# Second attention layer, last head group: which slots of the engine orders carry the early transposes for the next FFN phase

A Trainium2 kernel in raw Bass, reviewed for correctness before it was run.

## The reference

~~~python
import numpy as np
import jax
import jax.numpy as jnp
def _softmax(x, axis=-1):
    return jax.nn.softmax(x, axis=axis)
def _gelu(x):
    return jax.nn.gelu(x, approximate=True)
def _silu(x):
    return jax.nn.silu(x)
def _sigmoid(x):
    return jax.nn.sigmoid(x)
def _layernorm(x, axis=-1, eps=1e-05):
    m = jnp.mean(x, axis=axis, keepdims=True)
    v = jnp.var(x, axis=axis, keepdims=True)
    return (x - m) / jnp.sqrt(v + eps)
def _scatter_add(tgt, idx, src, axis=0):
    return tgt.at[idx].add(src)
def _segment_sum(src, seg, n):
    return jax.ops.segment_sum(src, seg, n)
kernel_name = 'mk_macaron_d2_jaxref_r8_5182d2'
def setup_inputs(seed: int=0):
    np.random.seed(seed)
    _w = jnp.asarray
    def _L0_attn_setup():
        import jax, jax.numpy as jnp
        import numpy as np
        import math
        NUM_HEADS = 16
        ROPE_BASE = 10000.0
        def _rope_cos_sin(seq_len, head_dim, dtype):
            half = head_dim // 2
            inv_freq = 1.0 / ROPE_BASE ** (jnp.arange(0, head_dim, 2, dtype=jnp.float32) / head_dim)
            t = jnp.arange(seq_len, dtype=jnp.float32)
            freqs = jnp.einsum('i,j->ij', t, inv_freq)
            cos = jnp.cos(freqs).astype(dtype)[None, None]
            sin = jnp.sin(freqs).astype(dtype)[None, None]
            return (cos, sin)
        def _apply_rope(x, cos, sin):
            half = x.shape[-1] // 2
            x1, x2 = (x[..., :half], x[..., half:])
            return jnp.concatenate([x1 * cos - x2 * sin, x2 * cos + x1 * sin], axis=-1)
        key = jax.random.key(seed)
        ks = jax.random.split(key, 5)
        B, S, H = (2, 256, 256)
        scale = 1.0 / math.sqrt(H)
        return {'hidden_states': jax.random.normal(ks[0], (B, S, H), dtype=jnp.float32), 'Wq': jax.random.normal(ks[1], (H, H), dtype=jnp.float32) * scale, 'Wk': jax.random.normal(ks[2], (H, H), dtype=jnp.float32) * scale, 'Wv': jax.random.normal(ks[3], (H, H), dtype=jnp.float32) * scale, 'Wo': jax.random.normal(ks[4], (H, H), dtype=jnp.float32) * scale}
    _L0_attn_in = _L0_attn_setup()
    def _L0_ffn_setup():
        import jax, jax.numpy as jnp
        import numpy as np
        L, N, E, H, K = (256, 8, 256, 1024, 8)
        key = jax.random.key(seed)
        ks = jax.random.split(key, 6)
        return {'x': jax.random.normal(ks[0], (L, N, E), dtype=jnp.float32), 'proj1': jax.random.normal(ks[1], (H, E), dtype=jnp.float32) * 0.02, 'proj1_bias': jax.random.normal(ks[2], (H,), dtype=jnp.float32) * 0.02, 'proj2': jax.random.normal(ks[3], (E, H), dtype=jnp.float32) * 0.02, 'proj2_bias': jax.random.normal(ks[4], (E,), dtype=jnp.float32) * 0.02, 'gate_w': jax.random.normal(ks[5], (E, K), dtype=jnp.float32)}
    _L0_ffn_in = _L0_ffn_setup()
    def _L1_attn_setup():
        import jax, jax.numpy as jnp
        import numpy as np
        B, S, HID = (2, 256, 256)
        NH, NKV, HD = (16, 4, 128)
        KV_DIM = NKV * HD
        key = jax.random.key(seed)
        ks = jax.random.split(key, 7)
        sc = 0.02
        return {'hidden_states': jax.random.normal(ks[0], (B, S, HID), dtype=jnp.float32), 'Wq': jax.random.normal(ks[1], (NH * HD, HID), dtype=jnp.float32) * sc, 'Wk': jax.random.normal(ks[2], (KV_DIM, HID), dtype=jnp.float32) * sc, 'Wv': jax.random.normal(ks[3], (KV_DIM, HID), dtype=jnp.float32) * sc, 'Wo': jax.random.normal(ks[4], (HID, NH * HD), dtype=jnp.float32) * sc, 'bo': jnp.zeros((HID,), dtype=jnp.float32)}
    _L1_attn_in = _L1_attn_setup()
    def _L1_ffn_setup():
        import jax, jax.numpy as jnp
        import numpy as np
        N_BLOCKS = 6
        DIM = 256
        HIDDEN = 4 * DIM
        LN_EPS = 1e-05
        W_SCALE = 0.02
        def _block(x, w1, b1, w2, b2):
            h = jax.nn.gelu(jnp.einsum('bsd,hd->bsh', x, w1) + b1, approximate=False)
            return jnp.einsum('bsh,dh->bsd', h, w2) + b2 + x
        def _layernorm(x, g, b):
            mu = jnp.mean(x, axis=-1, keepdims=True)
            var = jnp.mean(jnp.square(x - mu), axis=-1, keepdims=True)
            return (x - mu) * jax.lax.rsqrt(var + LN_EPS) * g + b
        key = jax.random.key(seed)
        ks = jax.random.split(key, 4)
        x = jax.random.normal(ks[0], (4, 256, DIM), dtype=jnp.float32)
        W1 = jax.random.normal(ks[1], (N_BLOCKS, HIDDEN, DIM), dtype=jnp.float32) * W_SCALE
        B1 = jnp.zeros((N_BLOCKS, HIDDEN), dtype=jnp.float32)
        W2 = jax.random.normal(ks[2], (N_BLOCKS, DIM, HIDDEN), dtype=jnp.float32) * W_SCALE
        B2 = jnp.zeros((N_BLOCKS, DIM), dtype=jnp.float32)
        LN_G = jnp.ones((N_BLOCKS - 1, DIM), dtype=jnp.float32)
        LN_B = jnp.zeros((N_BLOCKS - 1, DIM), dtype=jnp.float32)
        return {'x': x, 'W1': W1, 'B1': B1, 'W2': W2, 'B2': B2, 'LN_G': LN_G, 'LN_B': LN_B}
    _L1_ffn_in = _L1_ffn_setup()
    _d = {'L0_attn_hidden_states': _L0_attn_in['hidden_states'], 'L0_attn_Wq': _L0_attn_in['Wq'], 'L0_attn_Wk': _L0_attn_in['Wk'], 'L0_attn_Wv': _L0_attn_in['Wv'], 'L0_attn_Wo': _L0_attn_in['Wo'], 'L0_ffn_proj1': _L0_ffn_in['proj1'], 'L0_ffn_proj1_bias': _L0_ffn_in['proj1_bias'], 'L0_ffn_proj2': _L0_ffn_in['proj2'], 'L0_ffn_proj2_bias': _L0_ffn_in['proj2_bias'], 'L0_ffn_gate_w': _L0_ffn_in['gate_w'], 'L1_attn_Wq': _L1_attn_in['Wq'], 'L1_attn_Wk': _L1_attn_in['Wk'], 'L1_attn_Wv': _L1_attn_in['Wv'], 'L1_attn_Wo': _L1_attn_in['Wo'], 'L1_attn_bo': _L1_attn_in['bo'], 'L1_ffn_W1': _L1_ffn_in['W1'], 'L1_ffn_B1': _L1_ffn_in['B1'], 'L1_ffn_W2': _L1_ffn_in['W2'], 'L1_ffn_B2': _L1_ffn_in['B2'], 'L1_ffn_LN_G': _L1_ffn_in['LN_G'], 'L1_ffn_LN_B': _L1_ffn_in['LN_B']}
    _x0 = _d['L0_attn_hidden_states']
    _d['L0_attn_hidden_states'] = jax.random.normal(jax.random.fold_in(jax.random.key(seed), 1), (2, 1024, 256), dtype=_x0.dtype)
    del _x0
    return _d
def reference(L0_attn_hidden_states, L0_attn_Wq, L0_attn_Wk, L0_attn_Wv, L0_attn_Wo, L0_ffn_proj1, L0_ffn_proj1_bias, L0_ffn_proj2, L0_ffn_proj2_bias, L0_ffn_gate_w, L1_attn_Wq, L1_attn_Wk, L1_attn_Wv, L1_attn_Wo, L1_attn_bo, L1_ffn_W1, L1_ffn_B1, L1_ffn_W2, L1_ffn_B2, L1_ffn_LN_G, L1_ffn_LN_B):
    def _L0_attn_ref(hidden_states, Wq, Wk, Wv, Wo):
        import jax, jax.numpy as jnp
        import numpy as np
        import math
        NUM_HEADS = 16
        ROPE_BASE = 10000.0
        def _rope_cos_sin(seq_len, head_dim, dtype):
            half = head_dim // 2
            inv_freq = 1.0 / ROPE_BASE ** (jnp.arange(0, head_dim, 2, dtype=jnp.float32) / head_dim)
            t = jnp.arange(seq_len, dtype=jnp.float32)
            freqs = jnp.einsum('i,j->ij', t, inv_freq)
            cos = jnp.cos(freqs).astype(dtype)[None, None]
            sin = jnp.sin(freqs).astype(dtype)[None, None]
            return (cos, sin)
        def _apply_rope(x, cos, sin):
            half = x.shape[-1] // 2
            x1, x2 = (x[..., :half], x[..., half:])
            return jnp.concatenate([x1 * cos - x2 * sin, x2 * cos + x1 * sin], axis=-1)
        B, S, H = hidden_states.shape
        nh = NUM_HEADS
        hd = H // nh
        def proj(W):
            y = jnp.einsum('bsh,oh->bso', hidden_states, W)
            return y.reshape(B, S, nh, hd).transpose(0, 2, 1, 3)
        q, k, v = (proj(Wq), proj(Wk), proj(Wv))
        cos, sin = _rope_cos_sin(S, hd, hidden_states.dtype)
        q = _apply_rope(q, cos, sin)
        k = _apply_rope(k, cos, sin)
        scores = jnp.einsum('bhqd,bhkd->bhqk', q, k) / math.sqrt(hd)
        causal = jnp.triu(jnp.full((S, S), -jnp.inf, dtype=scores.dtype), k=1)
        scores = scores + causal[None, None]
        probs = jax.nn.softmax(scores, axis=-1)
        ctx = jnp.einsum('bhqk,bhkd->bhqd', probs, v)
        ctx = ctx.transpose(0, 2, 1, 3).reshape(B, S, H)
        out = jnp.einsum('bsh,oh->bso', ctx, Wo)
        return out
    def _L0_ffn_ref(x, proj1, proj1_bias, proj2, proj2_bias, gate_w):
        import jax, jax.numpy as jnp
        import numpy as np
        L, N, E, H, K = (256, 8, 256, 1024, 8)
        dst = jnp.argmax(jnp.einsum('lne,ek->lnk', x, gate_w), axis=-1)
        h = jax.nn.gelu(jnp.einsum('lne,he->lnh', x, proj1) + proj1_bias, approximate=False)
        out = jnp.einsum('lnh,eh->lne', h, proj2) + proj2_bias
        del dst
        return out
    def _L1_attn_ref(hidden_states, Wq, Wk, Wv, Wo, bo):
        import jax, jax.numpy as jnp
        import numpy as np
        B, S, HID = (2, 256, 256)
        NH, NKV, HD = (16, 4, 128)
        KV_DIM = NKV * HD
        b, s, _ = hidden_states.shape
        q = (hidden_states @ Wq.T).reshape(b, s, NH, HD).transpose(0, 2, 1, 3)
        k = (hidden_states @ Wk.T).reshape(b, s, NKV, HD).transpose(0, 2, 1, 3)
        v = (hidden_states @ Wv.T).reshape(b, s, NKV, HD).transpose(0, 2, 1, 3)
        g = NH // NKV
        k_rep = jnp.repeat(k, g, axis=1)
        v_rep = jnp.repeat(v, g, axis=1)
        qf = q.astype(jnp.float32)
        kf = k_rep.astype(jnp.float32)
        scores = jnp.einsum('bhqd,bhkd->bhqk', qf, kf)
        causal = jnp.tril(jnp.ones((s, s), dtype=bool))[None, None]
        neg = jnp.finfo(scores.dtype).min
        scores = jnp.where(causal, scores, neg)
        attn = jax.nn.softmax(scores, axis=-1).astype(v.dtype)
        out = jnp.einsum('bhqk,bhkd->bhqd', attn, v_rep)
        out = out.transpose(0, 2, 1, 3).reshape(b, s, NH * HD)
        return out @ Wo.T + bo
    def _L1_ffn_ref(x, W1, B1, W2, B2, LN_G, LN_B):
        import jax, jax.numpy as jnp
        import numpy as np
        N_BLOCKS = 6
        DIM = 256
        HIDDEN = 4 * DIM
        LN_EPS = 1e-05
        W_SCALE = 0.02
        def _block(x, w1, b1, w2, b2):
            h = jax.nn.gelu(jnp.einsum('bsd,hd->bsh', x, w1) + b1, approximate=False)
            return jnp.einsum('bsh,dh->bsd', h, w2) + b2 + x
        def _layernorm(x, g, b):
            mu = jnp.mean(x, axis=-1, keepdims=True)
            var = jnp.mean(jnp.square(x - mu), axis=-1, keepdims=True)
            return (x - mu) * jax.lax.rsqrt(var + LN_EPS) * g + b
        for i in range(N_BLOCKS):
            x = _block(x, W1[i], B1[i], W2[i], B2[i])
            if i < N_BLOCKS - 1:
                x = _layernorm(x, LN_G[i], LN_B[i])
        return x
    x = L0_attn_hidden_states
    x = x + 0.5 * _L0_ffn_ref(_layernorm(x, axis=-1), L0_ffn_proj1, L0_ffn_proj1_bias, L0_ffn_proj2, L0_ffn_proj2_bias, L0_ffn_gate_w)
    x = x + _L0_attn_ref(_layernorm(x, axis=-1), L0_attn_Wq, L0_attn_Wk, L0_attn_Wv, L0_attn_Wo)
    x = x + 0.5 * _L0_ffn_ref(_layernorm(x, axis=-1), L0_ffn_proj1, L0_ffn_proj1_bias, L0_ffn_proj2, L0_ffn_proj2_bias, L0_ffn_gate_w)
    x = x + 0.5 * _L1_ffn_ref(_layernorm(x, axis=-1), L1_ffn_W1, L1_ffn_B1, L1_ffn_W2, L1_ffn_B2, L1_ffn_LN_G, L1_ffn_LN_B)
    x = x + _L1_attn_ref(_layernorm(x, axis=-1), L1_attn_Wq, L1_attn_Wk, L1_attn_Wv, L1_attn_Wo, L1_attn_bo)
    x = x + 0.5 * _L1_ffn_ref(_layernorm(x, axis=-1), L1_ffn_W1, L1_ffn_B1, L1_ffn_W2, L1_ffn_B2, L1_ffn_LN_G, L1_ffn_LN_B)
    return x
_drawn_inputs = setup_inputs
def setup_inputs(seed=0):
    import zlib
    import numpy as np
    out = dict(_drawn_inputs(seed))
    spreads = {'L1_attn_bo': (0.0, 0.1),
     'L1_ffn_B1': (0.0, 0.1),
     'L1_ffn_B2': (0.0, 0.1),
     'L1_ffn_LN_G': (1.0, 0.2),
     'L1_ffn_LN_B': (0.0, 0.1)}
    factors = {'L0_ffn_proj1_bias': 7.437}
    for name, (base, spread) in spreads.items():
        noise = np.random.default_rng([zlib.crc32(name.encode()), seed]).standard_normal(out[name].shape)
        drawn = base * np.exp(spread * noise) if base else spread * noise
        out[name] = jnp.asarray(drawn.astype(out[name].dtype))
    for name, factor in factors.items():
        out[name] = (out[name] * factor).astype(out[name].dtype)
    return out
~~~

## The kernel before

This version passed the check below.

Parts that the change does not touch are left out, as marked.

~~~python
from contextlib import ExitStack
import concourse.bass as bass
import numpy as np
from concourse import mybir
from concourse.alu_op_type import AluOpType as ALU
PART = 128
BATCH, SEQ, DIM = 2, 1024, 256
TOKENS = BATCH * SEQ
HIDDEN = 1024
BLOCKS = 6
CHUNK = 512
CHUNKS = TOKENS // CHUNK
TILES = TOKENS // PART
TPC = CHUNK // PART
KD = DIM // PART
HT = HIDDEN // PART
EPS = 1e-5
HEADS = 16
HD0 = DIM // HEADS
HD1 = 128
KV1 = 4
GROUP = 4
GROUPS = BATCH * HEADS // GROUP
QT = SEQ // PART
ROPE_BASE = 10000.0
MASKED = -1e30
RSQRT_GUESS = 0x5F3759DF
# ... lines 28 to 31 left out
FFN_BLOCKS = (1, 1, BLOCKS, BLOCKS)
PHASES = len(FFN_BLOCKS)
PT_SLOTS = 4
STEPS = 2 * 2 * PART + PART // 2
HROW = PART // 2
VW = HD0 + 1
V_W = 4 * KD * DIM
P_STEPS = 3
STACK = 3 * HD0
LAG = 3
def P_AT(qt):
    return PART * qt * (qt + 1) // 2
PARTS = ((1, 0), (0, 1), (0, 0))
PRE = (0, 1, 3)
def build(nc, a):
    f32, f32r, i32, bf16 = mybir.dt.float32, mybir.dt.float32r, mybir.dt.int32, mybir.dt.bfloat16
    ACT = mybir.ActivationFunctionType
    AX = mybir.AxisListType
    ctx = ExitStack()
    with ctx:
        def sb(name, shape, dt=f32, stack=ctx):
            return stack.enter_context(nc.sbuf_tensor(name, shape, dt))
        def sem(name):
            return ctx.enter_context(nc.semaphore(name))
# ... lines 56 to 130 left out
        V_F = (v_first, v_second)
        PT0 = [pT0_first[:, n, :, :] for n in range(P_STEPS - 1)] + [pT0_last[:, :, :]]
        xT_QK = [tuple(xT[:, part, :, b * SEQ:(b + 1) * SEQ] for part in range(2)) for b in range(BATCH)]
        QK = [(q_xb[:, :, :], k_xb[:, :, :]), xT_QK[0], (q_own[:, :, :], k_own[:, :, :]), xT_QK[1]]
        qk_dram = nc.dram_tensor("qk_dram", (2, DIM, 2, TOKENS), f32, kind="Internal").ap()
        ps = ctx.enter_context(nc.psum_tensor("ps", [PART, 8, CHUNK], f32))
        HPS, YPS, TPS = 0, 4, 6
# ... lines 138 to 211 left out
        EARLY = 2
        BEGUN = (1, 3)
# ... lines 214 to 227 left out
        def walk(p, engine, step):
            def at(blk, c, par, kind):
                return p.g0 + CHUNKS * blk + c, p.s0 + CHUNKS * blk + c, c, blk, par, kind
            def block_steps(blk, par, kind, before):
                prev = None
                if before:
                    prev = at(blk - 1, CHUNKS - 1, 1 - par, before)
                elif p.k == 2:
                    prev = tail(phase(1))
                step(at(blk, 0, par, kind), prev)
                if p.pre and isinstance(blk, int) and blk == 0:
                    for c in range(1, CHUNKS):
                        step(at(blk, c, par, kind), at(blk, c - 1, par, kind))
# ... lines 241 to 243 left out
            par0, last = p.n0 % 2, p.blocks - 1
            block_steps(0, par0, p.last if last == 0 else "inner", None)
            if p.blocks > 1:
                with engine.Fori(0, (p.blocks - 2) // 2) as i:
# ... lines 248 to 250 left out
        def owner(p, at):
            return phase(1) if p.k == 2 and isinstance(at[0], int) and at[0] < p.g0 else p
        def first_block(p, at):
            return p.pre and isinstance(at[3], int) and at[3] == 0
        def tail(p):
            return (p.g0 + CHUNKS * p.blocks - 1, p.s0 + CHUNKS * p.blocks - 1, CHUNKS - 1,
                    p.blocks - 1, (p.n0 + p.blocks - 1) % 2, p.last)
        def positive(v):
            return not isinstance(v, int) or v > 0
        def wait(e, semaphore, v):
            if positive(v):
                e.wait_ge(semaphore, v)
        def wait_apart(e, *waits):
            for _, v in waits:
                if not isinstance(v, int):
                    e.compute_val(v)
            e.wait_ge(tab_ready, 1)
# ... lines 268 to 287 left out
        def pe_step(pe, p, at, prev):
# ... lines 289 to 314 left out
            for j in range(HT):
# ... lines 316 to 320 left out
                if j >= LAG:
                    pe_second(pe, at, j - LAG)
                elif prev is not None:
                    pe_second(pe, prev, HT - LAG + j)
                if opening and c == 1 and j == LAG:
# ... lines 326 to 328 left out
            if opening and c == 0:
                pe_transpose_chunk(pe, p.s0 - 2)
            if prev is not None and prev[5] != "final":
                pe_transpose_chunk(pe, prev[1])
        def pe_second(pe, at, j):
# ... lines 334 to 363 left out
        def act_step(act, p, at, prev):
# ... lines 365 to 374 left out
            for j in range(HT + 1):
# ... lines 376 to 385 left out
                if first_block(p, at) and (c, j) in ((0, HT), (1, 5)):
                    act_affine(act, p.s0 - EARLY + c, EARLY + c, 0)
                if j == HT and prev is not None and prev[5] != "final":
                    act_affine(act, prev[1], prev[2], prev[3] + 1 if prev[5] == "inner" else 0)
        NORM_LINKS = 14
        def dve_take(dve, p, at):
# ... lines 392 to 410 left out
            if kind != "inner":
                nc.vector.scalar_tensor_tensor(x[:, tiles, :], rb[:], 0.5, x[:, tiles, :], ALU.mult, ALU.add)\
                    .then_inc(x_updated, 1)
                wait_apart(dve, (x_updated, CHUNKS * p.k + c + 1))
        def dve_norm(dve, s, c, inner, xb_made, before, chunks=1, early=None, first=False):
            n = [0]
            def link(ins):
# ... lines 418 to 425 left out
            def src(t):
                return rb[:, t, :] if inner else x[:, bass.ds(c * TPC + t, 1), :]
            def statistics(chunk=None):
                for t in range(tiles) if chunk is None else range(chunk * TPC, (chunk + 1) * TPC):
                    last = nc.vector.bn_stats(stats[:, t, :], src(t))
                if chunk in (None, chunks - 1):
                    link(last)
            def variance():
                for t in range(tiles):
                    last = nc.vector.bn_aggr(mv[:, t, :], stats[:, t, :])
                link(last)
                link(nc.vector.tensor_scalar(var[:, 0:tiles], mv[:, 0:tiles, 1], EPS, None, ALU.add))
                link(nc.vector.tensor_scalar(nt[:, 0:tiles].bitcast(i32), var[:, 0:tiles].bitcast(i32), 1, None,
                                             ALU.logical_shift_right))
                link(nc.vector.tensor_scalar(rstd[:, 0:tiles].bitcast(i32), nt[:, 0:tiles].bitcast(i32), -1.0,
# ... lines 441 to 447 left out
            def apply(chunk):
                assert n[0] == NORM_LINKS
                if not early:
                    wait(dve, tr_ready, s + chunk)
                elif chunk:
                    dve.wait_ge(*early)
                if not isinstance(xb_made, int) or xb_made > 0:
                    wait(dve, xb_ready, xb_made + chunk)
                for t in range(TPC):
# ... lines 457 to 472 left out
        def dve_step(dve, p, at, prev):
# ... lines 474 to 479 left out
            if opening and c < 2:
                if c == 0:
                    late_norm[:] = dve_first_norms(dve) if p.k == 0 else dve_late_norm(dve, p)
                late = late_norm[:-1] if c == 0 else late_norm[-1:]
            if prev is not None and prev[5] != "final":
                of = owner(p, prev)
                parts = dve_norm(dve, prev[1], prev[2], prev[5] == "inner", xb_before(of, prev),
# ... lines 487 to 492 left out
            for j in range(HT):
# ... lines 494 to 505 left out
                if j == 4 and splits_next(p, kind):
                    dve_split(dve, p, at)
                if j == 1 and prev is not None:
                    dve_take(dve, owner(p, prev), prev)
                if 2 <= j < 6:
# ... lines 511 to 513 left out
                if opening and (c, j) == (1, 5):
                    dve_low_input(dve, p.s0 - 1, EARLY + 1)
            assert not parts and not late
            if opening and c == 0:
                dve_low_input(dve, p.s0 - 2, EARLY)
            if prev is not None and prev[5] != "final":
                dve_low_input(dve, prev[1], prev[2])
        late_norm = []
        def dve_first_norms(dve):
            return dve_norm(dve, 1, 1, False, 0, 1, CHUNKS - 1)
        def dve_late_norm(dve, p):
            xb_made = CHUNKS * BLOCKS + EARLY if p.k == 3 else 0
            return dve_norm(dve, p.s0 - EARLY, EARLY, False, xb_made, p.norms0 - 1, EARLY)
        def dve_early_norm(dve, p):
            if p.k == 1:
                return dve_norm(dve, 0, 0, False, 0, p.norms0 - 2, EARLY, (ring_ready, RING.index(("R", 0, 1)) + 1))
            turned = (misc_ready, uses(GROUPS - 1, "n", 1, 1) + 1)
            return dve_norm(dve, 0, 0, False, CHUNKS * BLOCKS, p.norms0 - 2, EARLY, turned)
        def dve_entry(dve, p):
            if p.k != 0:
                return
            dve.wait_ge(x_loaded[0], 16)
            for part in dve_norm(dve, 0, 0, False, 0, 0, first=True):
                part()
            entry_low(dve, nc.vector, p, (0, 1))
            dve_low_input(dve, 0, 0)
            entry_low(dve, nc.vector, p, (2, 3))
            dve.wait_ge(xn_ready, 1)
        def dve_tail(dve, p):
            if p.k == 3:
                dve_take(dve, p, tail(p))
        xb_flat = xb[:, :, :].rearrange("p t e -> p (t e)")
        xb_raw = xb_flat.rearrange("p (h n) -> p h n", h=2)
        def pool_residual(pool, c):
            nc.gpsimd.tensor_tensor(xb[:, bass.ds(c * TPC, TPC), :], xn[:], rows[:, B2_1:B2_1 + 1, :]
                                    .broadcast_to([PART, TPC, DIM]), ALU.add).then_inc(xb_ready, 1)
        def pool_xb(pool, s, c, blk, scaled):
            wait_apart(pool, (xn_ready, s + 1))
            tiles = bass.ds(c * TPC, TPC)
            def row(r):
                return rows[:, bass.ds(r, 1), :].broadcast_to([PART, TPC, DIM])
            if blk is None:
                pool_residual(pool, c)
            else:
                nc.gpsimd.tensor_tensor(xb[:, tiles, :], xn[:], row(GAIN + blk), ALU.mult)\
                    .then_inc(xb_scaled, 1)
                wait_apart(pool, (xb_scaled, scaled + 1))
                nc.gpsimd.tensor_tensor(xb[:, tiles, :], xb[:, tiles, :], row(B2_1 + 1 + blk), ALU.add)\
                    .then_inc(xb_ready, 1)
        def quarter(buffer, q):
            return buffer[:, q // 2, q % 2 * HIDDEN:(q % 2 + 1) * HIDDEN]
        def entry_raw(p):
            return wraw if p.k == 3 else xb_raw
        def entry_high(act, p, quarters=range(4)):
            if p.k == 0 and quarters[0] == 0:
                act.wait_ge(w_first, 16)
            else:
                act.wait_ge(w_loaded, 16 * (p.n0 + 1))
            for q in quarters:
                nc.scalar.activation(quarter(w[p.n0 % 2][:, 0], q), quarter(entry_raw(p), q), ACT.Copy)\
                    .then_inc(w_high, 1)
        def entry_low(e, engine, p, quarters):
            for q in quarters:
                e.wait_ge(w_high, 4 * p.n0 + q + 1)
                engine.tensor_tensor(quarter(w[p.n0 % 2][:, 1], q), quarter(entry_raw(p), q),
                                     quarter(w[p.n0 % 2][:, 0], q).bitcast(f32), ALU.subtract).then_inc(w_split, 1)
        w_flat = [[w[p][:, part, :, :].rearrange("p h n -> p (h n)") for part in range(2)] for p in range(2)]
        wraw_flat = wraw[:, :, :].rearrange("p h n -> p (h n)")
        def splits_next(p, kind):
            return kind == "inner" or p.k == 1
        def act_split(act, p, at):
            g, s, c, blk, par, kind = at
            n, cols = p.n0 + blk + 1, bass.ds(c * HIDDEN, HIDDEN)
            wait_apart(act, (w_loaded, 16 * (n + 1)), (mm2_done, (n - 1) * (HT * CHUNKS)))
            nc.scalar.activation(w_flat[1 - par][0][:, cols], wraw_flat[:, cols], ACT.Copy).then_inc(w_high, 1)
        def dve_split(dve, p, at):
            g, s, c, blk, par, kind = at
            n, cols = p.n0 + blk + 1, bass.ds(c * HIDDEN, HIDDEN)
            wait_apart(dve, (w_high, 4 * n + c + 1))
            nc.vector.tensor_tensor(w_flat[1 - par][1][:, cols], wraw_flat[:, cols],
                                    w_flat[1 - par][0][:, cols].bitcast(f32), ALU.subtract).then_inc(w_split, 1)
        def pool_post(pool, p, at):
            g, s, c, blk, par, kind = at
            if p.k == 1:
                pool_xb(pool, s, c, None, None)
            elif p.l1 and kind == "inner":
                pool_xb(pool, s, c, blk, CHUNKS * blk + c + (CHUNKS * (BLOCKS - 1) if p.k == 3 else 0))
        def pool_step(pool, p, at, prev):
            g, s, c, blk, par, kind = at
            if prev is not None:
                pool_post(pool, owner(p, prev), prev)
        def xb_before(p, at):
            g, s, c, blk, par, kind = at
            if p.k == 0:
                return 0
            if p.k == 1:
                return c
            if p.k == 2:
                return CHUNKS + CHUNKS * blk + c if kind == "inner" else CHUNKS * BLOCKS
            return CHUNKS * BLOCKS + CHUNKS + CHUNKS * blk + c
        S_PS, AV_PS, MISC_PS = 0, 6, 7
        T_BANKS = (4, 5)
        ORDER = dict(
            pe=("s6 wo3- s7 k0' m0 t2 t3 k1' v0' v1' q0' m1 m2 m3 t4 t5 q1' m4 t6 t7 m5 "
               "s0' s1' wo0 t8 m6 t9 wo1 t10 m7 s2' t11 w0' s3' m8 m9 m10 m11 s4' w1' "
               "s5' t0' t1' wo2"),
            act=("k0 exp6- high2- k1 high3- exp7- q0 c0- high4- high5- q1 high6- high7- exp0 high8- high9- "
               "exp1 high10- w0 high11- exp2 exp3 c1- w1 exp4 high0 exp5 high1"),
            dve=("k0 k1 max7- v0 low2- low3- inv0- v1 inv1- inv2- q0 inv3- c0- low4- low5- "
               "q1 low6- inv4- inv5- max0 low7- wo0- low8- max1 low9- wo1- low10- inv6- "
               "max2 max3 low11- w0 max4 c1- inv7- w1 max5 wo2- low0 max6 wo3- low1"),
        )
        EARLY_AT = (1, 2)
        def in_order(engine, heads, first=0, last=GROUP, closing=None):
            todo = []
            for h in heads:
                for word in ORDER[engine].split():
                    item = word.strip("'-0123456789")
                    head = h + word.count("'") - word.count("-")
                    if item == "k" and closing is not None and head - 1 - closing in EARLY_AT:
                        todo.append(("n", head - 1, 2 * (head - 1 - closing - EARLY_AT[0]) + int(word.strip("'k"))))
                        continue
                    of_group = {"k": 0, "v": 0, "w": 0}.get(item, head % GROUP)
                    if first <= head < last and head % GROUP == of_group:
                        todo.append((item, head, int(word[len(item):].strip("'-"))))
            return todo
        def count_in(engine, items, per_group):
            order = [item for item in in_order(engine, range(-1, 3 * GROUP + 1), 0, 3 * GROUP, 2 * GROUP)
                     if item[0] in items]
            counts = [{(item, h - group * GROUP, k): n - group * per_group
                       for n, (item, h, k) in enumerate(order) if h // GROUP == group} for group in range(3)]
            assert [len(count) for count in counts] == [per_group, per_group, per_group + 2 * EARLY]
            return counts
        def which_group(i1):
            return 1 if not isinstance(i1, int) or 0 < i1 < GROUPS - 1 else 2 * (i1 > 0)
        USES = count_in("pe", ("k", "v", "w", "q", "wo", "n"), A1_MISC)
        HIGHS = count_in("act", ("k", "w", "q", "n"), A1_HIGHS)
        assert USES == count_in("dve", ("k", "v", "w", "q", "wo", "n"), A1_MISC)
        def uses(i1, item, h, n):
            group = i1 + h // GROUP
            return A1_MISC * group + USES[which_group(group)][item, h % GROUP, n]
        def score_banks(qt):
            return (S_PS + qt, 1) if qt < 4 else (S_PS + 2 * (qt % 2), 2)
        def score_view(qt):
            bank, n = score_banks(qt)
            return ps[:, bank:bank + n, :].rearrange("p b n -> p (b n)")[:, 0:(qt + 1) * PART]
        def p_rows(qt):
            whole, at = (p_lo, P_AT(qt)) if qt < 4 else (p_hi, P_AT(qt) - P_AT(4))
            return whole[:, at:at + (qt + 1) * PART]
        BANK_USED = {0: -1, 1: -1, 2: 0, 3: 0, 4: 2, 5: 4, 6: 5, 7: 6}
        def key_tile(m):
            qc, kt = (0, m) if m < 4 else (1, m - 4)
            return qc, kt, max(0, kt - 4 * qc)
        def attention(e, engine, items):
            def run(i1, *span):
                group = [items(e, i1 + over) for over in (-1, 0, 1)]
                ahead = opening_items(e, engine) if isinstance(i1, int) and i1 == 0 else {}
                for item, head, n in in_order(engine, *span):
                    for part in ahead.pop((item, head, n), ()):
                        part()
                    group[head // GROUP + 1][item](head % GROUP, n)
                assert not ahead
            run(0, range(-1, GROUP), 0, 2 * GROUP)
            with e.Fori(1, GROUPS - 1) as i1:
                run(i1, range(GROUP), -1, 2 * GROUP)
            group = [items(e, GROUPS - 1 + over) for over in (-1, 0)]
            closing = closing_items(e, engine)
            for item, head, n in in_order(engine, range(GROUP + 1), -1, GROUP, 0):
                for at in [at for at in closing if at == (item, head, n)]:
                    closing.pop(at)()
                group[head // GROUP + 1][item](head % GROUP, n)
            assert not closing
        def opening_items(e, engine):
            p, at = phase(2), tail(phase(2))
            g, s, c = at[:3]
            if engine == "pe":
                def turned():
                    e.wait_ge(misc_free, uses(0, "w", 0, 1) + 1)
                    pe_transpose_chunk(e, s)
                return {("k", 0, 0): [lambda: pe_second(e, at, HT - 3), lambda: e.wait_ge(aff_done, s)],
                        ("k", 0, 1): [lambda: pe_second(e, at, HT - 2)],
                        ("v", 0, 0): [lambda: pe_second(e, at, HT - 1)],
                        ("t", 0, 0): [lambda: e.wait_ge(y_free, 2 * g + 2)],
                        ("s", 0, 6): [turned],
                        ("m", 0, 0): [lambda: e.wait_ge(aff_done, s + 1)]}
            if engine == "act":
                return {("q", 0, 0): [lambda: nc.scalar.activation(rowsum[:, 0, 0:KD], gT[:, 0:KD], ACT.Exp)],
                        ("exp", 0, 6): [lambda: act_affine(e, s, c, 0)]}
            norm = dve_norm(e, s, c, False, xb_before(p, at), s - p.s0 + p.norms0)
            return {("v", 0, 0): [lambda: dve_take(e, p, at)], ("q", 0, 0): norm[:1], ("q", 0, 1): norm[1:2],
                    ("max", 0, 1): norm[2:3], ("max", 0, 2): norm[3:4], ("max", 0, 3): norm[4:5],
                    ("max", 0, 4): norm[5:], ("max", 0, 7): [lambda: dve_low_input(e, s, c)]}
        def closing_items(e, engine):
            p = phase(3)
            if engine == "act":
                return {("high", 3, 10): lambda: entry_high(e, p, (0, 1))}
            if engine == "dve":
                norm = dve_early_norm(e, p)
                def begin():
                    e.wait_ge(misc_free, A1_MISC * (GROUPS - 2))
                    norm[0]()
                return {("max", 0, 6): begin, ("max", 0, 7): norm[1], ("low", 0, 3): norm[2], ("low", 0, 6): norm[3],
                        ("low", 0, 8): norm[4], ("max", 1, 1): norm[5], ("max", 2, 1): norm[6]}
            return {}
        def projection_bank(which, half, i1, h=0):
            if which == "q" and half and h == 0 and isinstance(i1, int) and i1 == 0:
                return S_PS + 2
            return S_PS + (which == "v") if which in ("k", "v") and half else MISC_PS
        def group_of(i1):
            return i1, i1 // (GROUPS // BATCH), i1 % (GROUPS // BATCH)
        def a1_piece(part, which, h=0, k=0):
            at = {"k": 0, "v": 1, "q": 2 + h, "o": 6 + h}[which] * DIM
            if which == "o":
                return w_o1[:, part, h * DIM:(h + 1) * DIM]
            return w_kvq[:, part, at + k * HD1:at + (k + 1) * HD1]
        A1_PIECE = {"k": 0, "v": 1, "q": 2, "o": 6}
        def pe_att(pe, i1):
            i, b, g = group_of(i1)
            def scores(h, qt):
                u, width = GROUP * i + h, (qt + 1) * PART
                wait(pe, exp_done, QT * u + BANK_USED[qt])
                if qt == 0:
                    pe.wait_ge(misc_free, uses(i1, "q", h, 0) + 1)
                if qt == (2 if h == 0 and isinstance(i1, int) and i1 == 0 else 4):
                    pe.wait_ge(misc_free, uses(i1, "q", h, 1) + 1)
                base = score_banks(qt)[0]
                for bank in range((width + CHUNK - 1) // CHUNK):
                    n = min(CHUNK, width - bank * CHUNK)
                    dst = ps[:, base + bank, 0:n]
                    q, k = slice(qt * PART, (qt + 1) * PART), slice(bank * CHUNK, bank * CHUNK + n)
                    diagonal = bank == qt // 4
                    for x3, (qp, kp) in enumerate(PARTS):
                        last = nc.tensor.matmul(dst, q_sb[:, h % 2, qp, q], k_sb[:, kp, k],
                                                start=x3 == 0, stop=x3 == 2 and not diagonal)
                    if diagonal:
                        last = nc.tensor.matmul(ps[:, base + bank, n - PART:n], ident_b[:], mask_b[:],
# ... lines 750 to 772 left out
            def project(which, h, half):
                pe.wait_ge(w1_split, 10 * i1 + A1_PIECE[which] + h + 1)
                pe.wait_ge(xT_ready, S_ATT[1] - (2 if isinstance(i1, int) and i1 == 0 else 0))
                if projection_bank(which, half, i1, h) != MISC_PS:
                    wait(pe, exp_done, QT * GROUP * i - 1)
# ... lines 778 to 909 left out
        def last_use(piece):
            return max(n + 1 for uses_ in USES for (which, h, _), n in uses_.items()
                       if which not in "wn" and piece == A1_PIECE["o" if which == "wo" else which] + h)
        a1_raw = wraw_flat.rearrange("p (n e) -> p n e", e=DIM)
        def pool_split_a1(pool, i, first, pieces=range(10)):
            wait_apart(pool, (w1_loaded, 16 * (i + 1)))
            for piece in pieces:
                tile, at = (w_kvq, piece) if piece < 6 else (w_o1, piece - 6)
                cols = slice(at * DIM, (at + 1) * DIM)
                if not first:
                    wait_apart(pool, (misc_ready, A1_MISC * (i - 1) + last_use(piece)))
                nc.gpsimd.tensor_copy(tile[:, 0, cols], a1_raw[:, piece, :]).then_inc(w1_high, 1)
# ... lines 922 to 924 left out
        PIECES = [(chunk, qk, half) for chunks, halves in (((0, 1), (0,)), ((0, 1), (1,)), ((2, 3), (0, 1)))
                  for chunk in chunks for half in halves for qk in range(2)]
        N_PIECES = len(PIECES)
        V_FROM, U_FROM = 6, 10
# ... lines 929 to 936 left out
        def value_pair(n):
            return n - V_FROM if 0 <= n - V_FROM < TILES // 2 else None
        def act_split_a0(act, piece):
            act.wait_ge(a_loaded, 16)
# ... lines 941 to 1044 left out
        TILE_STEPS = [(0, kt) for kt in range(4)] + [(1, kt) for kt in (0, 5, 1, 6, 2, 7, 3, 4)]
        ROW_STEPS = [[(4, 0)], None, [(5, 0)], [(6, 0)], [(3, 0)], [(2, 0)], [(1, 0), (5, 1)], None,
                     [(7, 0)], [(6, 1)], [(7, 1)], [(0, 0), (4, 1)]]
        T_GROUP = 2 * len(TILE_STEPS)
        AHEAD, AV_LAG = 8, 1
# ... lines 1050 to 1052 left out
        RING_PS = (4, 5, 7)
        AV0_PS = 6
        def plan_a0():
            todo, last_t = [], T_GROUP * GROUPS
            def rows_of(j):
                g, (u, p) = j // T_GROUP, divmod(j % T_GROUP, 2)
                if ROW_STEPS[u]:
                    todo.extend(("U", g, u, p, a) for a in range(2))
                if j % T_GROUP == T_GROUP - 1:
                    todo.append(("J", g))
                if g and j % T_GROUP == 1:
                    todo.append(("N", g - 1))
            todo.append(("S",))
            norm = {n: (n,) for n in range(6)}
            beside = 0
# ... lines 1068 to 1072 left out
            for n in range(N_PIECES):
                for swap in range(2):
                    todo.append(("Q", n, swap))
                    if n >= U_FROM:
                        rows_once()
                    todo.append(("P", n, swap))
                    if n >= U_FROM:
                        rows_once()
                if value_pair(n) is not None:
                    todo.append(("V", value_pair(n)))
                if n >= U_FROM:
                    rows_once()
                todo += [("L", k) for k in norm.get(n, ())]
                if n == V_FROM + 1:
                    todo.append(("G",))
            for j in range(beside, T_GROUP + AHEAD):
                rows_of(j)
# ... lines 1090 to 1096 left out
            def weigh():
# ... lines 1098 to 1100 left out
                product += 1
                todo.append(("A", g, s))
                if (qc, kt) in ((0, 3), TILE_STEPS[-1]):
                    todo.append(("X", g, qc))
                    lagging.append(("C", g, qc))
            def context():
                _, g, qc = lagging.pop(0)
                todo.append(("C", g, qc))
                i, b = (tile - 1) // 4 if tile < 2 * last_t else steps, g // GROUP
                if g % GROUP == 1:
                    late.setdefault(i + 2, []).append(("E", b, 0, qc))
                if g % GROUP == GROUP - 1:
                    late.setdefault(i + 1, []).append(("E", b, 1, qc))
                    late.setdefault(i + 3, []).append(("O", b, 2 * qc))
                    late.setdefault(i + 4, []).append(("O", b, 2 * qc + 1))
            row = sum(word[0] == "U" for word in todo)
            for letter in ORDER_A0 * GROUPS:
                if letter == "T":
                    i, (p, a) = tile // 4, divmod(tile % 4, 2)
                    if tile % 4 == 0:
                        todo += late.pop(i - 1, [])
                        todo += begin.get(i - (GROUPS - 1) * len(TILE_STEPS), [])
                    todo.append(("T", i // len(TILE_STEPS), i % len(TILE_STEPS), p, a))
                    tile += 1
                elif letter == "U" and row < len(halves) * GROUPS:
                    todo.append(("U", row // len(halves), *halves[row % len(halves)]))
                    row += 1
                    if row % len(halves) == 0:
                        todo.append(("J", row // len(halves) - 1))
                elif letter == "N" and turned < GROUPS:
                    todo.append(("N", turned))
                    turned += 1
                elif letter == "A" and behind:
# ... lines 1134 to 1142 left out
            for i in sorted(late):
                todo += late[i]
            return todo
        PLAN = plan_a0()
        RING = [word for word in PLAN if word[0] in "UNCEOR"]
        BY_BOTH = [item for item in RING if item[0] in "NER"]
        def run_a0(todo):
            for word in PLAN:
                if word[0] in todo:
                    todo[word[0]](*word[1:])
        def tile_step(s):
            qc, kt = TILE_STEPS[s]
            q0 = max(0, kt - 4 * qc) * PART
            return qc, kt, q0, CHUNK - q0, kt >= 4 * qc
        def row_step(u):
            qt, kc = ROW_STEPS[u][0]
            return min(CHUNK, (qt + 1) * PART - kc * CHUNK), kc == qt // 4
        def ring_bank(item):
            n = RING.index(item)
            return n, ps[:, RING_PS[n % 3], :]
        def pe_attend_a0(pe):
            def ring(item):
                n, bank = ring_bank(item)
                wait(pe, ring_free, n - 2)
                return bank
            def causal(a, dst, turned, part, first=None):
                rows64 = slice(a * HROW, (a + 1) * HROW)
                at = (2 * turned + part) * PART
                return nc.tensor.matmul(dst[:, part * HROW:(part + 1) * HROW], steps_b[rows64, at:at + PART],
                                        steps_b[rows64, 4 * PART:4 * PART + HROW], start=first is True,
                                        stop=part == 1 and first is None, skip_group_check=first is not None)
            def second_tail():
                for j in range(HT - 3, HT):
# ... lines 1176 to 1185 left out
            TERMS = [(wp, xp, k) for wp, xp in PARTS for k in range(KD)]
# ... lines 1187 to 1209 left out
            def rows(g, u, p, a):
# ... lines 1211 to 1224 left out
                for n, (qt, kc) in enumerate(blocks):
                    last = nc.tensor.matmul(dst[:, n * width:(n + 1) * width],
                                            QK[g % 4][0][stack, p, qt * PART:(qt + 1) * PART],
                                            QK[g % 4][1][stack, p, kc * CHUNK:kc * CHUNK + width],
                                            start=not diagonal, stop=n == len(blocks) - 1,
                                            skip_group_check=diagonal)
                last.then_inc(ring_ready, 1)
            def tiles(g, s, p, a):
# ... lines 1233 to 1241 left out
                last = nc.tensor.matmul(dst, QK[g % 4][1][stack, p, kt * PART:(kt + 1) * PART],
                                        QK[g % 4][0][stack, p, qc * CHUNK + q0:(qc + 1) * CHUNK],
                                        start=True, stop=not diagonal)
                for part in range(2 if diagonal else 0):
                    last = causal(a, dst, 1, part)
# ... lines 1247 to 1304 left out
            run_a0(dict(R=turn_early, S=second_tail, Q=piece_begin, P=piece, V=values, G=lambda: pe_transpose_chunk(pe, tail(phase(0))[1], YPS),
                        U=rows, T=tiles, A=weighted, N=turn_maxima, C=turn_context, E=turn_back, O=output))
        def act_attend_a0(act):
# ... lines 1308 to 1344 left out
            def piece(n, swap):
                slot = n % 2
                if not swap:
                    return
                act.wait_ge(rope_sum, n + 1)
# ... lines 1350 to 1357 left out
            run_a0(dict(R=high_early, H=lambda q: entry_high(act, phase(1), (q,)),
                        P=piece, V=values, G=lambda: act_affine(act, tail(phase(0))[1], CHUNKS - 1, 0, YPS),
                        T=tiles, X=take_context, N=high_maxima, E=high_context))
        def dve_attend_a0(dve):
# ... lines 1362 to 1437 left out
            run_a0(dict(Z=lambda q: entry_low(dve, nc.vector, phase(1), (q,)), Y=begin_next, R=low_early, S=lambda: dve_take(dve, p, at), P=piece, L=lambda k: norm[k](),
                        G=lambda: dve_low_input(dve, at[1], at[2]), U=rows, J=join_maxima, N=low_maxima, C=normalise, E=low_context, O=output))
        steps_raw = rb[:, 1:TPC, :].rearrange("p t e -> p (t e)")[:, 0:STEPS]
        ATT_END = {0: (ring_free, len(RING)), 1: (misc_free, A1_MISC * GROUPS + 2 * EARLY)}
        S_ATT = {0: CHUNKS * 2, 1: CHUNKS * (2 + 1 + 1 + BLOCKS) - EARLY}
        ATT_BEFORE = {1: 0, 3: 1}
# ... lines 1444 to 1507 left out
        def _(pool):
# ... lines 1509 to 1520 left out
            for k in range(PHASES):
# ... lines 1522 to 1544 left out
                if k == 3:
                    for c in range(EARLY, CHUNKS):
                        pool_xb(pool, p.s0 - CHUNKS + c, c, None, None)
                walk(p, pool, lambda at, prev: pool_step(pool, p, at, prev))
        @block.scalar
# ... lines 1550 to 1595 left out
def rotation():
# ... lines 1597 to 1599 left out
    cos = np.tile(np.cos(angles), (2, 1))
    sin = np.concatenate([-np.sin(angles), np.sin(angles)])
    one = np.stack([np.tile(v, (PART // HD0, 1)) for v in (cos, sin)], axis=1)
    return np.concatenate([one * f(HD0 ** -0.5), one], axis=1).astype(f)
def layout(d):
# ... lines 1605 to 1616 left out
    w_a0 = np.concatenate([heads(wq), heads(wq, True), heads(wk), heads(wk, True), heads(wv), heads(wo)], axis=1)
    row, col, half = np.arange(PART)[:, None] % HROW, np.arange(PART)[None], PART // 2
    steps = np.concatenate([col < row, col < row + half, col > row, col > row + half,
                            MASKED * (col[:, :half] == row)], axis=1).astype(f)
# ... lines 1621 to 1624 left out
    for n in range(KV1):
        rows = slice(n * HD1, (n + 1) * HD1)
        mine = [slice((GROUP * n + h) * HD1, (GROUP * n + h + 1) * HD1) for h in range(GROUP)]
        groups.append(np.concatenate([columns_of(wk1[rows]), columns_of(wv1[rows])]
                                     + [columns_of(wq1[r]) for r in mine] + [wo1[:, r].T for r in mine], axis=1))
    w_a1 = np.stack(groups * BATCH)
    return {
        "w_a0": w_a0, "steps": steps, "w_a1": w_a1, "rot": rotation(), "mask": np.triu(np.full((PART, PART), MASKED, f), 1),
        "x": np.ascontiguousarray(d["L0_attn_hidden_states"].reshape(TOKENS, DIM)),
        "ident": np.eye(PART, dtype=f),
        "b1": columns(np.concatenate([d["L0_ffn_proj1_bias"][None], d["L1_ffn_B1"]])),
        "gT": columns(d["L1_ffn_LN_G"]), "bT": columns(d["L1_ffn_LN_B"]),
        "rows": np.concatenate([d["L0_ffn_proj2_bias"][None], d["L1_attn_bo"][None], d["L1_ffn_B2"],
                                d["L1_ffn_LN_G"]]),
        "lnb": np.ascontiguousarray(d["L1_ffn_LN_B"]),
# ... lines 1640 to 1642 left out
def kernel(**inputs):
# ... lines 1644 to 1647 left out
    aps = {n: nc.dram_tensor(f"in_{n}", v.shape, mybir.dt.from_np(v.dtype), kind="ExternalInput").ap()
           for n, v in arrays.items()}
    aps["out"] = nc.dram_tensor("out", (TOKENS, DIM), mybir.dt.float32, kind="ExternalOutput").ap()
# ... lines 1651 to 1654 left out
~~~

## The change

While the last group of the second attention finishes, the kernel already normalises and transposes the first two chunks of the FFN phase that follows. The four transposes, items `n`, take word slots of `ORDER` that have no work of their own on the middle heads of the last group. This version puts them in the `w0`/`w1` slots instead of `k0`/`k1`, later in each head's stream. All engines and the use counts derive from the same `in_order`, so semaphore values follow the new places.

~~~diff
--- before.py
+++ after.py
@@ -629,10 +629,10 @@
             for h in heads:
                 for word in ORDER[engine].split():
                     item = word.strip("'-0123456789")
                     head = h + word.count("'") - word.count("-")
-                    if item == "k" and closing is not None and head - 1 - closing in EARLY_AT:
-                        todo.append(("n", head - 1, 2 * (head - 1 - closing - EARLY_AT[0]) + int(word.strip("'k"))))
+                    if item == "w" and closing is not None and head - 1 - closing in EARLY_AT:
+                        todo.append(("n", head - 1, 2 * (head - 1 - closing - EARLY_AT[0]) + int(word.strip("'w"))))
                         continue
                     of_group = {"k": 0, "v": 0, "w": 0}.get(item, head % GROUP)
                     if first <= head < last and head % GROUP == of_group:
                         todo.append((item, head, int(word[len(item):].strip("'-"))))
~~~

## The check

The check is the build for the chip, then a run in the instruction-level simulator with its race detector on. The run must end, and the outputs must be finite and agree with the reference within bounds. The ways it can end:

A. it passes
B. a data race: two accesses to the same memory (SBUF, PSUM or DRAM) that nothing orders, a PSUM bank conflict among them
C. a semaphore race: a wait that different increments can meet, or an increment or clear that is not ordered with a wait and can change what the wait sees
D. deadlock or hang: instructions wait on each other for ever, whether the build finds the cycle, the simulator stops, or the run times out
E. NaN or inf turns up in an output or on the way
F. wrong values: finite, but they differ from the reference by more than the check allows
G. a read of memory that was never written or still holds another tile's data, or an access out of bounds
H. the build refuses the kernel: no space, an operand or instruction that the hardware rules do not allow, or a check of the builder such as low-precision accumulation
I. the chip stops the program with an error

## The review, before the run

The edit moves four `n` items in the PE, ACT and DVE streams, and it changes the use numbers that `count_in` derives.

**Parsing and build asserts.** `wo3-` strips to item `wo`, so only `w0`/`w1` match. `int(word.strip("'w"))` gives 0 or 1. PE misc order at trip h is wo3[h-1], k, v, q0, q1 [h+1], wo0, wo1 [h], w0, w1 [h+1], wo2 [h]. DVE has the same order one trip later. `USES == count_in("dve", ...)` therefore still holds, and the last group still has `per_group + 2 * EARLY` items. Every key in `closing_items` still occurs in the streams, so `assert not closing` passes.

**ACT.** `HIGHS` is recomputed from the same words. Its `n` items lie at `w0`, `w1` of trips 2 and 3, in the same relative order. Safe by itself.

**Early normalisation on DVE.** `closing_items` is keyed on `max` and `low` items and did not move. `norm[5]`, the apply of chunk 0, runs before `("max", 1, 1)`. `norm[6]`, the apply of chunk 1, runs before `("max", 2, 1)`. Both fill the same `xn`. The second therefore waits through `elif chunk: dve.wait_ge(*early)`, with `turned = (misc_ready, uses(GROUPS - 1, "n", 1, 1) + 1)`. It needs PE to have finished both transposes of chunk 0.

**Where DVE consumes those transposes.** For trip 2 the DVE words run `k0 k1 ... max0 low7- wo0- low8- max1 low9- wo1- ... max2 max3 low11- w0 max4 c1- inv7- w1`.
- Before the edit, `n(1,0)` and `n(1,1)` sat at `k0 k1`, ahead of `max1`. DVE had drained both when it reached the wait, so the wait was already met.
- After the edit they sit at `w0` and `w1`, behind `max1`. DVE now waits for transposes whose predecessors in the bank it has not yet drained.

**Numbers.** A group has 2 k + 2 v + 2 w + 8 q + 16 wo = 30 misc uses, so the last group's uses are counted from 210. In the new order wo0(1) is use 226, wo1(1) is 227, n(1,0) is 228 and n(1,1) is 229. The DVE wait at `max(2,1)` is `misc_ready >= 230`. By then DVE has handled uses through wo0(1), so `misc_free` is 227. PE can still write wo1(1), which makes `misc_ready` 228. Use 228 needs bank 7 (`MISC_PS`) again, and that needs wo1(1) drained. DVE's `wo1-` comes after `max1`. PE may even stop sooner, at `t11`, if that reuses the bank of t9, whose `low9-` also follows `max1`. `misc_ready` cannot reach 230.

The PE and DVE `n` handlers are not in the shown part. That PE waits for `misc_free` before each use is inferred from the single misc bank and from `scores` waiting on `uses(...) + 1`. The Trainium skill's page "VectorE: DVE Perf Modes" offers no way round the block. The page "TensorE: Matmul & The Clock Gate" calls the VectorE queue strict FIFO, so DVE cannot run `wo1-` past the blocked wait.

**Other hazards.** DVE reaches the wait: `s1'` precedes `wo0` on PE, and nothing DVE needs before `max1` depends on an `n`. Chunk 0's apply at `max(1,1)` still precedes PE's first `n`, so `xn` is written before it is read. Earlier groups pass `closing=None` and their item orders are unchanged. Shapes, dtypes and numerics are untouched.

The least trustworthy place is the fixed `("max", 2, 1): norm[6]` against the moved `n` items: a circular wait between DVE and PE through bank 7.

A 3%, B 2%, C 1%, D 90%, E 0%, F 1%, G 1%, H 2%, I 0%

Forecast: D

## The result

The version deadlocked.

~~~text
DeadlockException: Deadlock detected!
simulate(): machine quiescent with 12 timeline(s) still parked — deadlock:
  core 0 I-20670: parked on DeviceAcquire { device: Engine { engine: PE, component: WAIT_STAGE }, role: OTHER, parts: DeviceParts { mask: 65535, mode: 0 } }
  core 0 I-20670: parked on SemWait { wait: SyncWait { sync_type: semaphore, id: 163, ant_name: Some("pt_low"), wait_mode: sem_ge_imm, wait_value: Some(358), wait_reg: None }, receive_overhead_ns: 29 }
  core 0 I-20672: parked on DeviceAcquire { device: Engine { engine: PE, component: WAIT_STAGE }, role: OTHER, parts: DeviceParts { mask: 65535, mode: 0 } }
  core 0 I-23201: parked on SemWait { wait: SyncWait { sync_type: semaphore, id: 113, ant_name: Some("w_split"), wait_mode: sem_ge_reg, wait_value: None, wait_reg: Some("SP_tmp_306") }, receive_overhead_ns: 0 }
  core 0 I-4409: parked on SemWait { wait: SyncWait { sync_type: semaphore, id: 158, ant_name: Some("max_ready"), wait_mode: sem_ge_imm, wait_value: Some(242), wait_reg: None }, receive_overhead_ns: 4 }
  core 0 I-829: parked on SemWait { wait: SyncWait { sync_type: semaphore, id: 123, ant_name: Some("xn_early"), wait_mode: sem_ge_imm, wait_value: Some(4), wait_reg: None }, receive_overhead_ns: 35 }
  core 0 I-831: parked on DeviceAcquire { device: Engine { engine: Pool, component: WAIT_STAGE }, role: OTHER, parts: DeviceParts { mask: 65535, mode: 0 } }
  core 0 I-833: parked on DeviceAcquire { device: Engine { engine: Pool, component: WAIT_STAGE }, role: OTHER, parts: DeviceParts { mask: 65535, mode: 0 } }
  core 0 I-835: parked on DeviceAcquire { device: Engine { engine: Pool, component: WAIT_STAGE }, role: OTHER, parts: DeviceParts { mask: 65535, mode: 0 } }
  core 0 I-837: parked on DeviceAcquire { device: Engine { engine: Pool, component: WAIT_STAGE }, role: OTHER, parts: DeviceParts { mask: 65535, mode: 0 } }
  core 0 I-839: parked on DeviceAcquire { device: Engine { engine: Pool, component: WAIT_STAGE }, role: OTHER, parts: DeviceParts { mask: 65535, mode: 0 } }
  core 0 I-9890: parked on SemWait { wait: SyncWait { sync_type: semaphore, id: 167, ant_name: Some("misc_ready"), wait_mode: sem_ge_imm, wait_value: Some(230), wait_reg: None }, receive_overhead_ns: 11 }
  Core 0: PE waits for DVE, DVE waits for PE.
  The program has branches, so an instruction said to be still to come may never run.
[cut]
~~~

## The repair

A later version passed the same check. Against the failing version:

~~~diff
--- before.py
+++ after.py
@@ -707,19 +707,19 @@
             p = phase(3)
             if engine == "act":
                 return {("high", 3, 10): lambda: entry_high(e, p, (0, 1))}
             if engine == "dve":
                 norm = dve_early_norm(e, p)
                 def begin():
                     e.wait_ge(misc_free, A1_MISC * (GROUPS - 2))
                     norm[0]()
                 return {("max", 0, 6): begin, ("max", 0, 7): norm[1], ("low", 0, 3): norm[2], ("low", 0, 6): norm[3],
-                        ("low", 0, 8): norm[4], ("max", 1, 1): norm[5], ("max", 2, 1): norm[6]}
+                        ("low", 0, 8): norm[4], ("max", 1, 1): norm[5], ("max", 2, 6): norm[6]}
             return {}
         def projection_bank(which, half, i1, h=0):
             if which == "q" and half and h == 0 and isinstance(i1, int) and i1 == 0:
                 return S_PS + 2
             return S_PS + (which == "v") if which in ("k", "v") and half else MISC_PS
         def group_of(i1):
             return i1, i1 // (GROUPS // BATCH), i1 % (GROUPS // BATCH)
         def a1_piece(part, which, h=0, k=0):
             at = {"k": 0, "v": 1, "q": 2 + h, "o": 6 + h}[which] * DIM
~~~

## Why

**The lines.** The edit moves the early transposes `n` from the `k` slots to the `w` slots of `ORDER`. `closing_items` keeps `("max", 2, 1): norm[6]`. `norm[6]` is the apply of chunk 1. It runs `dve.wait_ge(*early)` with `turned = (misc_ready, uses(GROUPS - 1, "n", 1, 1) + 1)`, because it writes the `xn` from which PE must first have transposed chunk 0.

**The wait value.** With 30 misc uses a group, the last group's uses are counted from 210. Counted in the new PE order, `n(1,0)` and `n(1,1)` are its items 18 and 19. The wait is therefore 210 + 19 + 1 = 230, the value on which I-9890 is parked.

**Code order on DVE, trip h = 2:** `... max0 low7- wo0- low8- max1 low9- wo1- ... max2 max3 low11- w0 ... w1 max5 wo2- low0 max6`. The wait stands before `max1`. Behind it come `low9-` (head 1), `wo1-` (head 1), and only then `w0` and `w1`, where `n` now lies.

**Code order on PE, trip h = 1:** `... t8 m6 t9 wo1 t10 m7 s2' t11 w0' ... w1'`. The slots `w0'` and `w1'` are `n(1,0)` and `n(1,1)`. `t11` stands before both.

**The cycle.**
- PE is parked on `pt_low` >= 358. At 12 `low` items a head and 48 a group, seven groups give 336. The remaining 22 are the 12 of head 0 and `low0` to `low9` of head 1.
- `t11` fits this, since `T_BANKS = (4, 5)` holds two banks and, if the transposes alternate between them, `t9` used the one that `t11` wants. DVE issues `low9` of head 1 only after its wait for 230.
- DVE waits for `n(1,1)`, which PE issues only after `t11`. PE has by then made 228 misc results, the last being `wo1` of head 1.

**The other parked instructions agree.** `max_ready` >= 242 is 224 + 16 + 2, which is `max(2,1)`, the item right behind `norm[6]`. DVE's own handling of `n(1,1)` comes later, so the parked wait is the one in `norm[6]`. The ACT order has `high9-` before `exp1`, so ACT, parked at that `exp1`, does not hold `low9` back. Pool's `xn_early` >= 4 fits an apply that never ran, though the lines that count it are left out. The SP wait on `w_split` looks like a follower too.

Before the edit the two transposes sat at `k0 k1`, the first words of DVE trip 2. DVE had dealt with them before it reached `max1`.

**The repair.** It changes one key, `("max", 2, 1): norm[6]` to `("max", 2, 6): norm[6]`. On DVE, `max6` follows `w0`, `w1` and `wo2-`. DVE has then supplied `low9` and `wo1` of head 1, and it has passed the results of `n(1,0)`, `n(1,1)` and the later use `wo2` of head 1. The wait for 230 is met when DVE reaches it. `n(2,2)`, which needs chunk 1, lies in PE trip 2, and DVE treats it in trip 3, so the later apply still precedes it. The wait itself stays and still protects `xn`, so this is a cure. The other entries of that dictionary are unchanged, and the `w` slots remain.

**Not settled.** The handlers of `t`, `m` and `n` are left out. That the parked PE instruction is `t11` and not `m9`, which may also need `low9`, follows from the bank count and the order. With `m9` DVE would still be blocked.

A key such as `("max", 2, 5)` also follows `w1` and should serve by the same argument (not run).

## On a chip

It would very probably hang there too (not run). The waits are semaphore waits in the code, and the Trainium skill's page "Debugging Trainium Hangs" lists an unsatisfiable set of semaphore waits as a cause of kernel hangs. Nothing lets DVE run `low9-` ahead of its blocked wait.

## The review in hindsight

The forecast was right, and the deciding step was to notice that `closing_items` "is keyed on `max` and `low` items and did not move" while the `n` items did. Laying the DVE words out in order then put `w0` and `w1` behind `max1`. The counted value `misc_ready >= 230` is the one the tool printed.

There is one real flaw. The closing sentence calls it "a circular wait between DVE and PE through bank 7". The tool shows PE parked on `pt_low` >= 358, which is `low9` of head 1. That fits the second route the review mentioned, with "PE may even stop sooner, at `t11`". In the PE order `t11` comes before `w0'`, and `T_BANKS = (4, 5)` gives only two banks. Both lines made `t11` the nearer stop, so it should have come first. It would also have removed the need to infer a `misc_free` wait in the `n` handler, on which the main argument leaned, though it rests on an inference of its own, a `pt_low` wait in the left-out `t` handler.

## What to carry to other kernels

When an item moves in a static schedule, look for work placed by a key next to other items that waits on the moved one; derived counts follow the move, but such keys do not. Write out each engine's order around the wait, and list what stands behind it that the other engine needs before it reaches the awaited item. An assert that two engines agree on the order of uses says nothing about waits outside that list. In a deadlock dump, turn each parked immediate value back into an item by dividing by the count per group, where each item raises the semaphore by one.
